# A change to a kernel

A Trainium2 kernel in raw Bass. Each change is traced through the code before it is run; then its result is given, and at the end why.

## The inputs

From the reference program:

~~~python
kernel_name = 'mk_sandwich_d2_jaxref_r4_8460d9'
~~~

The reference program's inputs, by name, type and shape:

~~~text
L0_attn_tokens: float32 [2, 1024, 512]
L0_attn_Wqg: float32 [512, 3072]
L0_attn_Wkv: float32 [512, 3072]
L0_attn_Wo: float32 [2048, 512]
L0_attn_ls_iaw: float32 [16]
L0_attn_ls_hws: float32 [16]
L0_ffn_gate_up_packed: int32 [2816, 64]
L0_ffn_gate_up_scales: float16 [4, 2816]
L0_ffn_down_packed: int32 [512, 176]
L0_ffn_down_scales: float16 [11, 512]
L1_attn_Wq: float32 [512, 512]
L1_attn_Wk: float32 [128, 512]
L1_attn_Wv: float32 [128, 512]
L1_attn_Wo: float32 [512, 512]
L1_ffn_gate_w: float32 [1408, 512]
L1_ffn_up_w: float32 [1408, 512]
L1_ffn_down_w: float32 [512, 1408]
L1_ffn_gate_s: float32 [1408]
L1_ffn_up_s: float32 [1408]
L1_ffn_down_s: float32 [512]
~~~

## The kernel

This version passes the check below. Parts that the changes do not touch are left out, as marked.

~~~python
import math
from collections import namedtuple
from contextlib import ExitStack
import concourse.bass as bass
from concourse import mybir
F32 = mybir.dt.float32
F32R = mybir.dt.float32r
BF16 = mybir.dt.bfloat16
F16 = mybir.dt.float16
I32 = mybir.dt.int32
ALU = mybir.AluOpType
ACT = mybir.ActivationFunctionType
AX = mybir.AxisListType
P = 128
B, N, D = 2, 1024, 512
NT = N // P
KD = D // P
H0, DK, DV = 16, 64, 128
HW = DK + DV
INTER = 1408
KI = INTER // P
G1, GS1, HD1 = 8, 4, 16
C1 = D + 2 * G1 * HD1
LN_EPS, RMS_EPS, NORM_EPS = 1e-5, 1e-6, 1e-12
RSQRT_MAGIC = float(0x5F3759DF)
OTHER = 27 * N
PAIRS = ((0, 0), (0, 1), (1, 0))
def place(t):
    return (t + NT // 2) % NT
class Stage:
    def __init__(self, nc, name):
        self.nc, self.name, self.ctx, self.sems = nc, name, ExitStack(), []
    def __enter__(self):
        return self
# ... lines 35 to 41 stand in the diff
                if i + 1 == len(numbers) or numbers[i + 1] != n + 1:
                    self.nc.sync.sem_clear(range(first, n + 1))
            self.nc.all_engine_barrier()
        return self.ctx.__exit__(*e)
    def part(self, name):
        p = Stage(self.nc, name)
        p.ctx, p.sems = self.ctx, self.sems
        return p
    def sb(self, name, shape, dt=F32):
        return self.ctx.enter_context(self.nc.sbuf_tensor(f"{self.name}_{name}", shape, dt))
    def ps(self, name, shape=(P, 512), dt=F32):
        return self.ctx.enter_context(self.nc.psum_tensor(f"{self.name}_{name}", list(shape), dt))
    def sem(self, name):
        s = self.ctx.enter_context(self.nc.semaphore(f"{self.name}_{name}"))
        self.sems.append(s)
        return s
class Region:
    def __init__(self, nc, base, tag, lo=0):
        self.nc, self.base, self.tag, self.at = nc, base, tag, lo
    def sb(self, name, shape, dt=F32):
        t = self.nc.alloc_sbuf_tensor_at(f"{self.tag}_{name}", shape, dt, offset=self.base + 4 * self.at)
        self.at += math.prod(shape[1:]) * {F32: 4, F32R: 4, I32: 4, F16: 2}[dt] // 4
        return t
class Extra:
    def sync(self, sp, t):
        pass
    def tensor(self, pe, t):
        pass
    def scalar(self, act, t):
        pass
    def vector(self, dve, t):
        pass
class Chain:
    def __init__(self, eng, sem):
        self.eng, self.sem, self.count, self.base = eng, sem, 0, 0
    def __call__(self, ins):
        self.mark(ins)
        self.settle()
    def mark(self, ins):
        ins.then_inc(self.sem, 1)
        self.count += 1
    def settle(self):
        self.eng.wait_ge(self.sem, self.base + self.count)
    def body(self, base):
        self.base, self.count = base, 0
def rsqrt(link, dve, y, x, tmp):
    link(dve.tensor_scalar(y.bitcast(I32), x.bitcast(I32), -0.5, RSQRT_MAGIC, ALU.mult, ALU.add))
    for _ in range(3):
        link(dve.scalar_tensor_tensor(out=tmp, in0=y, scalar=-0.5, in1=x, op0=ALU.mult, op1=ALU.mult))
        link(dve.tensor_tensor(tmp, tmp, y, ALU.mult))
        link(dve.scalar_tensor_tensor(out=y, in0=tmp, scalar=1.5, in1=y, op0=ALU.add, op1=ALU.mult))
RSQRT_LINKS = 10
_S2 = -(0.5 ** (1 / 3))
_S1 = (-_S2 / 2) ** (1 / 3)
_S0 = -((_S1 / 2) ** (1 / 3))
# ... lines 97 to 101 left out
        link(dve.scalar_tensor_tensor(out=tmp, in0=x, scalar=y, in1=y, op0=ALU.mult, op1=ALU.mult))
        link(dve.scalar_tensor_tensor(out=y, in0=tmp, scalar=-3 * scale * scale, in1=y, op0=ALU.add, op1=ALU.mult))
# ... lines 104 to 106 left out
def constants(nc, st, K):
    s_fill, s_ident, s_scal, s_e, s_fillm = (st.sem(n) for n in ("fill", "ident", "scal", "e", "fillm"))
    raw = st.sb("raw", [P, 2, H0])
    with nc.Block() as block:
        @block.sync
        def _(sp):
            for j, name in enumerate(("ls_iaw", "ls_hws")):
                sp.dma_start(raw[:, j, :], K[name].rearrange("(o h) -> o h", o=1).to_broadcast([P, H0])).then_inc(s_scal, 16)
        @block.gpsimd
        def _(pool):
            pool.memset(K["ident"][:], 0.0).then_inc(s_fill, 1)
            pool.wait_ge(s_fill, 1)
# ... lines 119 to 131 left out
        def _(dve):
# ... lines 133 to 136 left out
            link = Chain(dve, s_fill)
# ... lines 138 to 141 left out
class EnterTokens:
    SLOTS = 6
    def __init__(self, st, mem, tr_ps, K, x_in, prefetch=()):
        self.K, self.x_in, self.prefetch, self.tr_ps = K, x_in, prefetch, tr_ps
        self.x = [mem.sb(f"x{i}", [P, D]) for i in range(self.SLOTS)]
# ... lines 147 to 149 left out
        self.s_load = [st.sem(f"load{t}") for t in range(NT)]
        self.s_stat, self.s_hat, self.s_tr, self.s_dve = st.sem("stat"), st.sem("hat"), st.sem("tr"), st.sem("dve")
        self.s_xt_hi, self.s_xt_lo, self.s_prefetch = st.sem("xt_hi"), st.sem("xt_lo"), st.sem("prefetch")
        self.links = 0
    def load(self, sp, t):
        if t >= self.SLOTS:
            sp.wait_ge(self.s_tr, t - self.SLOTS + 1)
        sp.dma_start(self.x[t % self.SLOTS][:], self.x_in(t)).then_inc(self.s_load[t], 16)
# ... lines 158 to 163 left out
    def moments(self, dve, half):
        link = Chain(dve, self.s_dve)
        link.body(self.links)
        tiles = range(half * NT // 2, (half + 1) * NT // 2)
        cols = slice(half * NT // 2, (half + 1) * NT // 2)
        for t in tiles:
            dve.wait_ge(self.s_load[t], 16)
            link.mark(dve.bn_stats(self.stats[:, t, :], self.x[t % self.SLOTS][:]))
        link.settle()
        dve.memset(self.spare[:], 0.0)
        for t in tiles:
# ... lines 175 to 182 left out
    def hat(self, act, t):
        act.wait_ge(self.s_stat, 2 * t // NT + 1)
        x = self.x[t % self.SLOTS]
        act.activation(x[:], x[:], ACT.Identity, bias=self.shift[:, t:t + 1], scale=self.rstd[:, t:t + 1]).then_inc(self.s_hat, 1)
    def transposes(self, pe, t):
# ... lines 188 to 190 left out
        for k in range(KD):
            tr = pe.transpose(self.tr_ps[t % 2][:, k * P:(k + 1) * P], self.x[t % self.SLOTS][:, k * P:(k + 1) * P], self.K["ident"][:])
        tr.then_inc(self.s_tr, 1)
    def xt_hi(self, act, t):
        act.wait_ge(self.s_tr, t + 1)
        act.activation(self.K["xT"][0][:, :, t * P:(t + 1) * P], self.tr_ps[t % 2][:].rearrange("p (k n) -> p k n", k=KD),
                       ACT.Copy).then_inc(self.s_xt_hi, 1)
    def xt_lo(self, dve, t):
        xT, dst = self.K["xT"], slice(t * P, (t + 1) * P)
        dve.wait_ge(self.s_xt_hi, t + 1)
        dve.tensor_tensor(xT[1][:, :, dst], self.tr_ps[t % 2][:].rearrange("p (k n) -> p k n", k=KD),
                          xT[0][:, :, dst].bitcast(F32), ALU.subtract).then_inc(self.s_xt_lo, 1)
# ... lines 203 to 235 left out
def finish_tokens(st, mem, K, x_in, x_out, *, kc, src, w, y_ps, tr_ps=None, norm="layer", y_scale=None, more=True, bufs=None, chunks=None,
# ... lines 237 to 240 left out
    else:
        chunks = ((0, (kc + 1) // 2), ((kc + 1) // 2, kc))
        lhs = [[[mem.sb(f"lhs{c}{part}", [P, chunks[c][1] - chunks[c][0], P], F32R) for part in range(2)]] for c in range(2)]
# ... lines 244 to 257 left out
    s_load, s_store = [st.sem("load0"), st.sem("load1")], [st.sem("store0"), st.sem("store1")]
    s_u, s_new, s_stat, s_hat, s_tr = st.sem("u"), st.sem("new"), st.sem("stat"), st.sem("hat"), st.sem("tr")
    s_lhs_hi, s_lhs_lo, s_mm = st.sem("lhs_hi"), st.sem("lhs_lo"), st.sem("mm")
    s_xt_hi, s_xt_lo, s_dve = st.sem("xt_hi"), st.sem("xt_lo"), st.sem("dve")
# ... lines 262 to 324 left out
    def split_hi(act, t, c):
# ... lines 326 to 329 left out
        act.activation(part_of(t, c)[0][:], source(t, c), ACT.Copy).then_inc(s_lhs_hi, 1)
    def scalar(act):
        def xt_hi(t):
            act.wait_ge(s_tr, t + 1)
            act.activation(xT[0][:, :, t * P:(t + 1) * P], tr_ps[t % 2][:].rearrange("p (k n) -> p k n", k=KD),
                           ACT.Copy).then_inc(s_xt_hi, 1)
# ... lines 336 to 367 left out
    def split_lo(dve, t, c):
        dve.wait_ge(s_lhs_hi, nth[t, c] + 1)
        dve.tensor_tensor(part_of(t, c)[1][:], source(t, c), part_of(t, c)[0][:].bitcast(F32), ALU.subtract).then_inc(s_lhs_lo, 1)
    def vector(dve):
        link = Chain(dve, s_dve)
        def xt_lo(t):
            dst = slice(t * P, (t + 1) * P)
            dve.wait_ge(s_xt_hi, t + 1)
            dve.tensor_tensor(xT[1][:, :, dst], tr_ps[t % 2][:].rearrange("p (k n) -> p k n", k=KD),
                              xT[0][:, :, dst].bitcast(F32), ALU.subtract).then_inc(s_xt_lo, 1)
# ... lines 378 to 456 left out
def layer0_heads(nc, st, mem, K, Wqg, Wkv, fill_ps, sim_ps, agg_ps, wo, out0):
    ident, ident_r, xT, scal, oT = K["ident"], K["ident_r"], K["xT"], K["scal"], K["oT"]
    HALF = NT // 2
# ... lines 460 to 484 left out
    s_wraw, s_whi, s_wlo = st.sem("wraw"), st.sem("whi"), st.sem("wlo")
    s_fill, s_free = st.sem("fill"), st.sem("free")
    s_sim, s_aff, s_attn, s_core = st.sem("sim"), st.sem("aff"), st.sem("attn"), st.sem("core")
    s_sq, s_sums, s_qks, s_vn = st.sem("sq"), st.sem("sums"), st.sem("qks"), st.sem("vn")
    s_th, s_silu, s_gate = st.sem("th"), st.sem("silu"), st.sem("gate")
    s_agg, s_asq, s_n, s_tn, s_o = st.sem("agg"), st.sem("asq"), st.sem("n"), st.sem("tn"), st.sem("o")
    s_hc, s_dve = st.sem("hc"), st.sem("dve")
# ... lines 492 to 503 left out
    def sync(sp):
# ... lines 505 to 512 left out
        sp.wait_ge(s_fill, fill_base(H0 - 2, True) + NT)
# ... lines 514 to 519 left out
    def tensor(pe):
        pe.sem_inc(s_core, 2)
        def project(n, j, base):
# ... lines 523 to 530 left out
            mm.then_inc(s_fill, 1)
        def transposes_qk(n, half, base, fs=(0, 1, 2)):
            pe.wait_ge(s_qks, 2 * n + half + 1)
            for f in fs:
# ... lines 535 to 538 left out
                tr.then_inc(s_fill, 1)
        def transposes_out(n, base):
            pe.wait_ge(s_o, n + 1)
            for f in range(2):
# ... lines 543 to 545 left out
                tr.then_inc(s_fill, 1)
        def similar(n, e, j):
# ... lines 548 to 550 left out
            for c in range(2):
                out, cols = sim_ps[j % 2][:, c * 512:(c + 1) * 512], slice(c * 512, (c + 1) * 512)
# ... lines 553 to 596 left out
    def transposes_last(pe):
        base = fill_base(H0 - 1, True) + OUT
        pe.wait_ge(s_o, H0)
        for f in range(2):
# ... lines 601 to 603 left out
            tr.then_inc(s_fill, 1)
    def scalar(act):
# ... lines 606 to 608 left out
        def weights_hi(n):
            act.wait_ge(s_wraw, 48 * n + 48)
            act.activation(w[0][:], (K["w_raw"] if isinstance(n, int) and n == 0 else w_raw)[:], ACT.Copy).then_inc(s_whi, 1)
        def read_projected(n, j, base):
            if j == 0 and not (isinstance(n, int) and n == 0):
                act.wait_ge(s_vn, n)
            act.wait_ge(s_fill, base + j + 1)
            act.activation(qkvg[:, j, :], fill_ps[j % 2][:, 0:W3], ACT.Copy).then_inc(s_free, 1)
# ... lines 617 to 621 left out
        def read_qk(e, half, base, fs=(0, 1, 2)):
            cols = slice(half * 512, (half + 1) * 512)
            for f in fs:
                dst = (q_hl[e], q_lh[e], k_hl)[f]
                act.wait_ge(s_fill, base + f + 1)
                act.activation(dst[:, cols], fill_ps[(half + f) % 2][:], ACT.Copy).then_inc(s_free, 1)
        def read_out(n, base):
            for f in range(2):
                act.wait_ge(s_fill, base + f + 1)
                act.activation(oT[:, f * HALF:(f + 1) * HALF, bass.ds(n, 1), :].rearrange("p t a n -> p t (a n)"),
                               fill_ps[f][:].rearrange("p (t n) -> p t n", t=HALF), ACT.Copy).then_inc(s_free, 1)
# ... lines 633 to 643 left out
        def sums_out(n):
            act.wait_ge(s_core, NT * n + NT + 2)
            act.activation(agg[:], agg_ps[:], ACT.Copy).then_inc(s_agg, 1)
# ... lines 647 to 722 left out
    def vector(dve):
        dve.sem_inc(s_attn, 2)
        dve.sem_inc(s_sums, 1)
        link = Chain(dve, s_dve)
        def weights_lo(n):
            dve.wait_ge(s_whi, n + 1)
            dve.tensor_tensor(w[1][:], (K["w_raw"] if isinstance(n, int) and n == 0 else w_raw)[:], w[0][:].bitcast(F32),
                              ALU.subtract).then_inc(s_wlo, 1)
# ... lines 731 to 741 left out
        def split_qk(n, half):
            tiles = slice(half * HALF, (half + 1) * HALF)
            link(dve.tensor_tensor(qkn[:], qkvg[:, tiles, 0:SV].rearrange("p t (a d) -> p t a d", a=2),
                                   rn[:, :, 0:2].unsqueeze(3).to_broadcast([P, HALF, 2, DK]), ALU.mult))
            link(dve.tensor_copy(qks[:, tiles, :, 0, :], qkn[:]))
            link(dve.tensor_tensor(qks[:, tiles, :, 1, :], qkn[:], qks[:, tiles, :, 0, :].bitcast(F32), ALU.subtract))
            dve.tensor_copy(qks[:, tiles, :, 2, :], qkn[:]).then_inc(s_qks, 1)
        def values(n, e, half):
            tiles = slice(half * HALF, (half + 1) * HALF)
            ins = dve.tensor_tensor(vn[e][:, tiles, :], qkvg[:, tiles, SV:SG],
                                    rn[:, :, 2:3].to_broadcast([P, HALF, DV]), ALU.mult)
# ... lines 753 to 771 left out
        def out_gate(n, e):
# ... lines 773 to 776 left out
            link(dve.tensor_tensor(gate[e][:], gate[e][:], e_rn[:].unsqueeze(2).to_broadcast([P, NT, DV]), ALU.mult))
# ... lines 778 to 841 left out
class SplitWeights:
    def __init__(self, st, w, src, kc, cols, bufs=4, mem=None):
        self.w, self.src, self.kc, self.BUFS = w, src, kc, bufs
        self.raw = [(mem or st).sb(f"wraw{i}", [P, cols]) for i in range(bufs)]
        self.s_raw = [st.sem(f"sw_raw{i}") for i in range(bufs)]
        self.s_hi, self.s_lo = st.sem("sw_hi"), st.sem("sw_lo")
# ... lines 848 to 854 left out
    def split_hi_one(self, act, k):
        act.wait_ge(self.s_raw[k % self.BUFS], 16 * (k // self.BUFS + 1))
        act.activation(self.w[0][:, k, :], self.raw[k % self.BUFS][:], ACT.Copy).then_inc(self.s_hi, 1)
# ... lines 858 to 860 left out
    def split_lo_one(self, dve, k):
        dve.wait_ge(self.s_hi, k + 1)
        dve.tensor_tensor(self.w[1][:, k, :], self.raw[k % self.BUFS][:], self.w[0][:, k, :].bitcast(F32),
                          ALU.subtract).then_inc(self.s_lo, 1)
# ... lines 865 to 869 left out
class Fp4Weights:
    def __init__(self, st, mem, gu_words, gu_scales, down_words, down_scales, shift):
# ... lines 872 to 880 left out
        self.s_const, self.const_count = st.sem("const"), 16
    def load_constants(self, sp):
        sp.dma_start(self.shift[:], self.shift_dram).then_inc(self.s_const, 16)
    def load_gu(self, sp, raw, s_raw, i):
        sp.dma_start(raw[:].rearrange("p k a o -> p (k a o)"), self.words["gu"][i].unsqueeze(1).to_broadcast([16, 8, KD * 2 * P])).then_inc(s_raw, 16)
        sp.dma_start(self.sc_gu[:], self.gu_scales[i].unsqueeze(0).to_broadcast([P, KD * 2 * P])).then_inc(s_raw, 16)
    def load_down(self, sp, raw, s_raw, i):
        sp.dma_start(raw[:], self.words["down"][i].unsqueeze(1).to_broadcast([16, 8, D])).then_inc(s_raw, 16)
        sp.dma_start(self.sc_down[:], self.down_scales[i].unsqueeze(0).to_broadcast([P, D])).then_inc(s_raw, 16)
# ... lines 890 to 903 left out
class PlainWeights:
    def __init__(self, st, gate_t, up_t, down_t, gate_s, up_s):
# ... lines 906 to 911 left out
        self.s_const, self.const_count = st.sem("const"), 32
# ... lines 913 to 920 left out
class GateUp:
    ITEMS = [(0, 0), (1, 0), (0, 1), (1, 1)] + [(i, c) for i in range(2, KI) for c in range(2)]
    def __init__(self, st, mem, K, W, gu_ps, hT, wd, x_ready=None, sil_mem=None, flip=0):
# ... lines 924 to 926 left out
        self.w = [[mem.sb(f"w{e}{part}", [P, KD, 2, P], F32R) for part in range(2)] for e in range(2)]
# ... lines 928 to 931 left out
        self.s_rawg, self.s_rawd, self.s_valg, self.s_vald = (st.sem(x) for x in ("rawg", "rawd", "valg", "vald"))
        self.s_hig, self.s_hid, self.s_log, self.s_lod = (st.sem(x) for x in ("hig", "hid", "log", "lod"))
        self.s_mm, self.s_sil, self.s_h, self.s_dve = (st.sem(x) for x in ("mm", "sil", "h", "dve"))
# ... lines 935 to 1023 left out
    def value(self, dve, raw, which, s_val):
        link = Chain(dve, self.s_dve)
        link.body(self.links)
        for before in ("gu", "down"):
# ... lines 1028 to 1032 left out
    def lo_gu(self, dve, i):
        dve.wait_ge(self.s_hig, i + 1)
        dve.tensor_tensor(self.w[i % 2][1][:], self.val_gu[:], self.w[i % 2][0][:].bitcast(F32), ALU.subtract).then_inc(self.s_log, 1)
        if self.fp4:
            dve.wait_ge(self.s_log, i + 1)
    def lo_down(self, dve, i):
# ... lines 1039 to 1044 left out
        dve.tensor_tensor(self.wd[1][:, i, :], self.val_down[:], self.wd[0][:, i, :].bitcast(F32), ALU.subtract).then_inc(self.s_lod, 1)
# ... lines 1046 to 1082 left out
class QkvProjection(Extra):
    def __init__(self, st, w_mem, raw_free, K, src, ps, qkv, x_ready):
# ... lines 1085 to 1087 left out
        self.w, self.xT, self.ps, self.qkv, self.x_ready = w, K["xT"], ps, qkv, x_ready
        self.s_mm, self.s_q, self.s_kv = st.sem("mm"), st.sem("q"), st.sem("kv")
# ... lines 1090 to 1101 left out
    def read_q(self, act, t):
        act.wait_ge(self.s_mm, 2 * t + 1)
        act.activation(self.qkv[:, place(t), 0:D], self.ps[t % 2][0][:], ACT.Copy).then_inc(self.s_q, 1)
    def read_kv(self, dve, t):
        dve.wait_ge(self.s_mm, 2 * t + 2)
        dve.tensor_copy(self.qkv[:, place(t), D:C1], self.ps[t % 2][1][:, 0:C1 - D]).then_inc(self.s_kv, 1)
# ... lines 1108 to 1117 left out
        if 1 <= t <= KD:
            self.weights.split_hi_one(act, t - 1)
        for i in self.AT.get(t, ()):
            self.read_q(act, i)
    def vector(self, dve, t):
        if 1 <= t <= KD:
            self.weights.split_lo_one(dve, t - 1)
        for i in self.AT.get(t, ()):
            if i < 4:
                self.read_kv(dve, i)
class GateUpAhead(Extra):
    def __init__(self, gu, first, second, free=None):
        self.gu, self.first, self.second, self.free = gu, first, second, free
    def sync(self, sp, t):
        if t == self.first - 2:
            if self.free:
                self.free(sp)
            self.gu.load_gu(sp, 0)
            self.gu.W.load_constants(sp)
        if t == self.second - (0 if self.free else 2):
            self.gu.load_gu(sp, 1)
    def tensor(self, pe, t):
        if t == NT - 1:
            self.gu.item(pe, 0)
        if t == NT:
            self.gu.item(pe, 1, (0,))
        if t == NT + 1:
            self.gu.item(pe, 1, (1,))
    def scalar(self, act, t):
        if t == self.first:
            self.gu.hi_gu(act, 0)
        if t == self.second:
            self.gu.hi_gu(act, 1)
        if t == NT - 1:
            self.gu.silu(act, 0)
    def vector(self, dve, t):
        if t == self.first:
            self.gu.decode(dve, 0)
            self.gu.lo_gu(dve, 0)
        if t == self.second:
            self.gu.decode(dve, 1)
            self.gu.lo_gu(dve, 1)
        if t == NT:
            self.gu.product(dve, 0)
class OutWeights:
    def __init__(self, st, hi, raw, lo, src):
        self.w, self.raw, self.src = (hi, lo), raw, src
        self.s_raw, self.s_hi, self.s_lo = [st.sem(f"wo_raw{i}") for i in range(H0)], st.sem("wo_hi"), st.sem("wo_lo")
    def load(self, sp, k):
        sp.dma_start(self.raw[:, k, :], self.src[:, k, :]).then_inc(self.s_raw[k], 16)
    def split_hi(self, act, k):
        act.wait_ge(self.s_raw[k], 16)
        act.activation(self.w[0][:, k, :], self.raw[:, k, :], ACT.Copy).then_inc(self.s_hi, 1)
    def split_lo(self, pool, k):
        pool.wait_ge(self.s_hi, k + 1)
# ... lines 1173 to 1178 stand in the diff
    def sync(self, sp, t):
        if t == -1:
            for i in range(EnterTokens.SLOTS):
                self.e.load(sp, i)
        if t == 1:
            self.e.fetch(sp)
        if t == 4:
            for i in range(EnterTokens.SLOTS, NT):
                self.e.load(sp, i)
    def tensor(self, pe, t):
        for i in {2: (0, 1), 3: (2, 3), 6: (4, 5), 7: (6, 7)}.get(t, ()):
            self.e.transposes(pe, i)
    def scalar(self, act, t):
        for i in {2: (0, 1), 3: (2, 3), 6: (4, 5), 7: (6, 7)}.get(t, ()):
            self.e.xt_hi(act, i)
        for i in {1: (0, 1), 2: (2, 3), 5: (4, 5), 6: (6, 7)}.get(t, ()):
            self.e.hat(act, i)
    def vector(self, dve, t):
        for i in {2: (0, 1), 3: (2, 3), 6: (4, 5), 7: (6, 7)}.get(t, ()):
            self.e.xt_lo(dve, i)
        if t == 0:
            self.e.moments(dve, 0)
        if t == 5:
            self.e.moments(dve, 1)
def layer1_heads(nc, st, mem, late, K, qkv_proj, down, fill_ps, p1_ps, p2_ps, sum_ps):
    ident, ident_r, ident_b, mask_q, mask_k = (K[x] for x in ("ident", "ident_r", "ident_b", "mask_q", "mask_k"))
    qkv, ctx = K["qkv"], K["ctx"]
    HALF, BANKS, RING, LAG, TRIPLE = NT // 2, 3, 6, 4, 3
    ROWS, MROW, PAIR = 64, 3 * HD1, 2
    ex = [[mem.sb(f"ex{c}{j}", [P, 512]) for j in range(GS1)] for c in range(RING)]
    qa = [mem.sb(f"qa{e}", [P, NT, PAIR, P], F32R) for e in range(2)]
    ka = [mem.sb(f"ka{e}", [P, NT, P], F32R) for e in range(2)]
    va = [mem.sb(f"va{e}", [P, NT, 32]) for e in range(2)]
    qt = [[late.sb(f"qt{e}{p}", [P, N], F32R) for p in range(PAIR)] for e in range(TRIPLE)]
    kt = [late.sb(f"kt{e}", [P, N], F32R) for e in range(TRIPLE)]
    mx = [mem.sb(f"mx{p}", [P, 2, NT, 2]) for p in range(PAIR)]
    mm_ = mem.sb("m", [P, 2, NT])
    sums = mem.sb("sums", [P, N])
    causal = mem.sb("causal", [P, 512])
    rden = mem.sb("rden", [P, HALF, GS1])
    assert mem.at <= OTHER - NT * C1 and late.at <= 2 * HALF * 2 * N
    s_ka, s_qa, s_va = st.sem("ka"), st.sem("qa"), st.sem("va")
# ... lines 1221 to 1227 stand in the diff
            used = min(512, (i + 1) * P - lo)
            P1.append((i, lo, max(used, 256), used))
    P2 = []
    for h in range(2):
        for k in range(4 * h + 4):
            first = max(0, k * P - h * 512)
            P2.append((h, k, min(first, 256), first))
    SLOTS, NP1 = len(P2), len(P1)
    ORDER = [(s, 0) for s in range(LAG)]
    for s in range(SLOTS):
        ORDER.append((s, 1))
        if s + LAG < SLOTS:
            ORDER.append((s + LAG, 0))
    STEPS = len(ORDER)
    LAST = [ORDER.index((s, 1)) for s in range(SLOTS)]
    assert STEPS == PAIR * NP1
    def weigh_at(n):
        return [s for s in range(SLOTS) if LAST[s] + 3 == n]
    def fills(g):
        out = [(3, "m", g, 1, 0), (5, "m", g, 1, 1)] if g >= 0 else []
        if g >= 1:
            out += [(6, "o", g - 1, 0, 0), (7, "o", g - 1, 0, 1)]
        if g + 1 < G1:
            out += [(9, "q", g + 1, 1, 0), (10, "q", g + 1, 1, 1), (20, "m", g + 1, 0, 0), (22, "m", g + 1, 0, 1)]
        if g < 0:
            out += [(4, "k", 0, 0, 1), (4, "q", 0, 0, 1)]
        if g + 2 < G1:
# ... lines 1255 to 1261 stand in the diff
        AT[x[1] == "o"] += 1
# ... lines 1263 to 1268 stand in the diff
            _, kind, g, p, h = x
            if kind == "k":
                pe.wait_ge(s_ka, g + 2 if g else h + 1)
            if kind == "q":
                pe.wait_ge(s_qa, g + 2 if g else h + 1)
            if kind == "m":
                pe.wait_ge(s_mq, PAIR * g + p + 1)
            if kind == "o":
                pe.wait_ge(s_sum, 2 * g + h + 2)
            n = FILLED[x[1:]]
            if n > 1:
                pe.wait_ge(*FREED[FILL_ORDER[n - 2]])
            for t in range(HALF):
                tile, cols = h * HALF + t, slice(t * P, (t + 1) * P)
                if kind == "k":
                    tr = pe.transpose(fill_ps[:, cols].bitcast(F32R), ka[g % 2][:, place(tile), :], ident_r[:])
                elif kind == "o":
                    tr = pe.transpose(fill_ps[:, cols], sums[:, tile * P:(tile + 1) * P], ident[:])
                else:
                    tr = pe.transpose(fill_ps[:, cols].bitcast(F32R), qa[g % 2][:, place(tile), p, :], ident_r[:])
            tr.then_inc(s_fill, 1)
        def pass1(g, p, c):
            i, lo, n, used = P1[c]
            if c == 0:
                pe.wait_ge(*FREED["q", g, p, 0 if g == 0 and p == 0 else 1])
            if c == EARLY and g == 0 and p == 0:
                pe.wait_ge(*FREED["q", 0, 0, 1])
            for h in range(2):
                at = 2 * (NP1 * (PAIR * g + p) + c) + h
                rows = slice(ROWS * h, ROWS * h + MROW)
                pe.wait_ge(s_max, at + 1)
                mm = pe.matmul(p1_ps[at % BANKS][:, 0:n], qt[g % TRIPLE][p][rows, i * P:(i + 1) * P],
                               kt[g % TRIPLE][rows, lo:lo + n], start=True, stop=True)
                mm.then_inc(s_p1, 1)
        def pass2(g, n):
            s, p = ORDER[n]
            h2, k, lo, first = P2[s]
            diag = k * P - h2 * 512
            if s == 0:
                pe.wait_ge(*FREED["m", g, p, 0])
            if s == HALF:
                pe.wait_ge(*FREED["m", g, p, 1])
            if diag >= 0:
                for h in range(2):
                    at = 2 * (STEPS * g + n) + h
                    pe.wait_ge(s_exp, at + 1)
                    pe.matmul(p2_ps[at % BANKS][:, diag:diag + P], ident_b[:], mask_k[:], start=True, stop=False, skip_group_check=True)
            for h in range(2):
                at = 2 * (STEPS * g + n) + h
                rows = slice(ROWS * h, ROWS * h + ROWS)
                pe.wait_ge(s_exp, at + 1)
                pe.matmul(p2_ps[at % BANKS][:, lo:512], kt[g % TRIPLE][rows, k * P:(k + 1) * P],
                          qt[g % TRIPLE][p][rows, h2 * 512 + lo:(h2 + 1) * 512], start=(diag < 0), stop=True,
                          skip_group_check=True).then_inc(s_p2, 1)
        def weigh(g, s):
# ... lines 1324 to 1326 left out
            if s == 0:
                pe.wait_ge(s_va, g + 2)
            pe.wait_ge(s_exp, 2 * (STEPS * g + LAST[s]) + 2 + BANKS)
            for j in range(GS1):
                mm = pe.matmul(sum_ps[32 * j:32 * j + 32, first:512], va[g % 2][:, place(k), :],
                               ex[s % RING][j][:, first:512], start=(k == 0), stop=(k == 4 * h + 3))
            mm.then_inc(s_av, 1)
        def turn(g):
            todo = fills(g)
            for n in range(STEPS):
                for x in todo:
                    if x[0] == n:
                        fill(x)
                if g >= 0:
                    pass2(g, n)
                if g + 1 < G1 and (g >= 0 or n >= EARLY):
                    pass1(g + 1, n // NP1, n % NP1)
                if g >= 0:
                    for s in weigh_at(n):
                        weigh(g, s)
                if g >= 1:
                    for s in weigh_at(n + STEPS):
                        weigh(g - 1, s)
        qkv_proj.project(pe, 5)
        for x in FIRST:
            fill(x)
        pe.wait_ge(down.s_xt_lo, NT)
        pass1(0, 0, 0)
        pass1(0, 0, 1)
        qkv_proj.project(pe, 6)
        pass1(0, 0, 2)
        pass1(0, 0, 3)
        qkv_proj.project(pe, 7)
        for g in range(-1, G1):
            turn(g)
        for n in range(3):
            for s in weigh_at(n + STEPS):
                weigh(G1 - 1, s)
        for x in TAIL:
            fill(x)
    def scalar(act):
        act.sem_inc(s_exp, BANKS)
        act.sem_inc(s_sum, 1)
        def read_fill(x):
            _, kind, g, p, h = x
            act.wait_ge(s_fill, FILLED[x[1:]])
            cols = slice(h * 512, (h + 1) * 512)
            dst = kt[g % TRIPLE] if kind == "k" else qt[g % TRIPLE][p]
            act.activation(dst[:, cols], fill_ps[:], ACT.Copy).then_inc(s_free, 1)
        def exps(g, n):
            s, p = ORDER[n]
            h2, k, lo, first = P2[s]
            for h in range(2):
                at = 2 * (STEPS * g + n) + h
                act.wait_ge(s_p2, at + 1)
# ... lines 1382 to 1387 stand in the diff
                act.wait_ge(s_fill, FILLED["o", g - 1, 0, h])
            act.activation(sums[:, h * 512:(h + 1) * 512], sum_ps[:], ACT.Copy).then_inc(s_sum, 1)
        def turn(g):
            todo = fills(g)
            for n in range(STEPS):
                for x in todo:
                    if x[0] == n and x[1] != "o":
                        read_fill(x)
                if g >= 1 and n == 3:
# ... lines 1397 to 1402 stand in the diff
        for p in range(2):
            act.wait_ge(down.s_store[p], 16 * (NT // 2))
        for x in FIRST:
            read_fill(x)
        qkv_proj.read_q(act, 6)
        qkv_proj.read_q(act, 7)
        for g in range(-1, G1):
            turn(g)
        sums_out(G1 - 1, 1)
    def gpsimd(pool):
        link = Chain(pool, s_pool)
        def pads():
            pool.wait_ge(down.s_lhs_lo, 2 * NT)
            for e in range(2):
                spare = ka[e][:].rearrange("p t (h r) -> p t h r", h=2)
                link(pool.memset(spare[:, :, :, MROW:ROWS].bitcast(F32), 0.0))
                link(pool.memset(spare[:, :, :, MROW:MROW + 2].bitcast(F32), -1.0))
                link(pool.memset(qa[e][:].rearrange("p t a (h r) -> p (t a h) r", h=2)[:, :, MROW:ROWS].bitcast(F32), 0.0))
# ... lines 1421 to 1450 stand in the diff
        qkv_proj.read_kv(dve, 4)
        for p in range(PAIR):
# ... lines 1453 to 1458 stand in the diff
                at = 2 * (NP1 * (PAIR * g + p) + c) + h
                dve.wait_ge(s_p1, at + 1)
                scores, best = p1_ps[at % BANKS][:, 0:used], mx[p][:, h, place(i), lo // 512:lo // 512 + 1]
                if i * P < lo + used:
                    dve.tensor_tensor_reduce(out=scores, in0=scores, in1=causal[:, 512 - used:512], scale=1.0, scalar=-3.0e38,
                                             op0=ALU.add, op1=ALU.max, accum_out=best).then_inc(s_max, 1)
                else:
                    dve.tensor_reduce(best, scores, AX.X, ALU.max).then_inc(s_max, 1)
            if c == NP1 - 1:
                q2 = qa[g % 2][:, :, p, :].rearrange("p t (h r) -> p h t r", h=2)
                dve.wait_ge(s_max, 2 * NP1 * (PAIR * g + p + 1) + BANKS)
                link(dve.tensor_tensor(mm_[:], mx[p][:, :, :, 0], mx[p][:, :, :, 1], ALU.max))
                link(dve.tensor_copy(q2[:, :, :, MROW], mm_[:]))
                dve.tensor_tensor(q2[:, :, :, MROW + 1], mm_[:], q2[:, :, :, MROW].bitcast(F32), ALU.subtract).then_inc(s_mq, 1)
                dve.wait_ge(s_mq, PAIR * g + p + 1)
        def output(x):
            _, _, g, _, h = x
            dve.wait_ge(s_fill, FILLED[x[1:]])
            y = fill_ps[:].rearrange("p (t j c) -> p t j c", t=HALF, j=GS1)
            link(dve.reciprocal(rden[:], y[:, :, :, HD1]))
            dst = ctx[:, h * HALF:(h + 1) * HALF, g * GS1 * HD1:(g + 1) * GS1 * HD1].rearrange("p t (j d) -> p t j d", j=GS1)
            dve.tensor_tensor(dst, y[:, :, :, 0:HD1], rden[:].unsqueeze(3).to_broadcast([P, HALF, GS1, HD1]), ALU.mult).then_inc(s_freeo, 1)
            dve.wait_ge(s_freeo, 2 * g + h + 1)
        def turn(g):
            todo = fills(g)
            for n in range(STEPS):
# ... lines 1485 to 1490 stand in the diff
        maxima(0, 0, 0)
        maxima(0, 0, 1)
        qkv_proj.read_kv(dve, 6)
        maxima(0, 0, 2)
        maxima(0, 0, 3)
        qkv_proj.read_kv(dve, 7)
        for g in range(-1, G1):
            turn(g)
        for x in TAIL:
            output(x)
    return tensor, scalar, gpsimd, vector
class OutTokens:
    def __init__(self, st, K, x_in, x_out, ctx, chi, clo, w, weights, y_ps, tr_ps, x_sb, gu):
        self.K, self.x_in, self.x_out, self.ctx, self.chi, self.clo = K, x_in, x_out, ctx, chi, clo
        self.w, self.weights, self.y_ps, self.tr_ps, self.u, self.gu = w, weights, y_ps, tr_ps, x_sb, gu
        self.new = [st.sb(f"new{i}", [P, D]) for i in range(2)]
        self.spare = st.sb("spare", [P, 1])
        self.stats, self.mv = st.sb("stats", [P, NT, 6]), [st.sb(f"mv{i}", [P, NT, 2]) for i in range(2)]
        self.rstd, self.shift = ([st.sb(f"{x}{i}", [P, NT]) for i in range(2)] for x in ("rstd", "shift"))
        self.var, self.tmp = st.sb("var", [P, NT]), st.sb("tmp", [P, NT])
        self.s_load, self.s_store = [st.sem(f"load{t}") for t in range(NT)], [st.sem(f"store{p}") for p in range(2)]
        self.s_ctr, self.s_chi, self.s_clo, self.s_mm = (st.sem(x) for x in ("ctr", "chi", "clo", "mm"))
        self.s_u, self.s_new, self.s_stat, self.s_hat = (st.sem(x) for x in ("u", "new", "stat", "hat"))
        self.s_tr, self.s_xt_hi, self.s_xt_lo, self.s_dve = (st.sem(x) for x in ("tr", "xt_hi", "xt_lo", "dve"))
    def sync(self, sp):
        def load(t):
            sp.dma_start(self.u[t][:], self.x_in(t)).then_inc(self.s_load[t], 16)
        self.weights.load(sp)
        for t in range(NT // 2):
            load(t)
        self.gu.load_gu(sp, 0)
        self.gu.W.load_constants(sp)
        for t in range(NT // 2, NT):
            load(t)
        self.gu.load_gu(sp, 1)
        for t in range(NT):
            sp.wait_ge(self.s_new, t + 1)
            sp.dma_start(self.x_out(t), self.new[t % 2][:]).then_inc(self.s_store[t % 2], 16)
    def stored(self, sp):
        for p in range(2):
            sp.wait_ge(self.s_store[p], 16 * (NT // 2))
    def tensor(self, pe):
        def ctx_transposes(t):
            if t >= 2:
                pe.wait_ge(self.s_clo, t - 1)
            for k in range(KD):
                tr = pe.transpose(self.tr_ps[t % 2][:, k * P:(k + 1) * P], self.ctx[:, t, k * P:(k + 1) * P], self.K["ident"][:])
            tr.then_inc(self.s_ctr, 1)
        def product(t):
            pe.wait_ge(self.s_clo, t + 1)
            if t >= len(self.y_ps):
                pe.wait_ge(self.s_u, t - len(self.y_ps) + 1)
            for k in range(KD):
                if t == 0:
                    self.weights.ready(pe, k)
# ... lines 1546 to 1570 left out
    def scalar(self, act):
        def ctx_hi(t):
            act.wait_ge(self.s_ctr, t + 1)
            act.activation(self.chi[:, :, t * P:(t + 1) * P], self.tr_ps[t % 2][:].rearrange("p (k n) -> p k n", k=KD), ACT.Copy).then_inc(self.s_chi, 1)
# ... lines 1575 to 1583 left out
        def xt_hi(t):
            act.wait_ge(self.s_tr, t + 1)
            act.activation(self.K["xT"][0][:, :, t * P:(t + 1) * P], self.tr_ps[t % 2][:].rearrange("p (k n) -> p k n", k=KD),
                           ACT.Copy).then_inc(self.s_xt_hi, 1)
# ... lines 1588 to 1609 left out
    def vector(self, dve):
        link = Chain(dve, self.s_dve)
        def ctx_lo(t):
            cols = slice(t * P, (t + 1) * P)
            dve.wait_ge(self.s_chi, t + 1)
            dve.tensor_tensor(self.clo[:, :, cols], self.tr_ps[t % 2][:].rearrange("p (k n) -> p k n", k=KD),
                              self.chi[:, :, cols].bitcast(F32), ALU.subtract).then_inc(self.s_clo, 1)
        def xt_lo(t):
            xT, cols = self.K["xT"], slice(t * P, (t + 1) * P)
            dve.wait_ge(self.s_xt_hi, t + 1)
            dve.tensor_tensor(xT[1][:, :, cols], self.tr_ps[t % 2][:].rearrange("p (k n) -> p k n", k=KD),
                              xT[0][:, :, cols].bitcast(F32), ALU.subtract).then_inc(self.s_xt_lo, 1)
# ... lines 1622 to 1624 left out
        def root(half, which):
            lo = half * NT // 2
            cols = slice(lo, lo + 4)
# ... lines 1628 to 1672 left out
def program(nc, T, out, stages=99):
    ctx = ExitStack()
    with ctx:
        def sb(name, shape, dt=F32):
            return ctx.enter_context(nc.sbuf_tensor(name, shape, dt))
        K = {"ident": sb("ident", [P, P]), "ident_r": sb("ident_r", [P, P], F32R), "ident_b": sb("ident_b", [P, P], BF16),
# ... lines 1679 to 1682 left out
        X = nc.sbuf_base - 4 * H0 * N
# ... lines 1684 to 1694 left out
        for b in range(B):
# ... lines 1696 to 1700 left out
            with Stage(nc, "layer0" + tag) as st:
                heads_st, out_st, gu_st, down_st, qkv_st = (st.part(x + tag) for x in ("heads0", "out0", "gu0", "down0", "qkv1"))
                late_st = st.part("heads1" + tag)
# ... lines 1704 to 1711 left out
                def at(lo, part, base=Y):
                    return Region(nc, base, part + tag, lo)
# ... lines 1714 to 1718 left out
                lhs = [[[at(18432 + part * 1024, "out0").sb(f"lhs0{part}", [P, 8, P], F32R) for part in range(2)]],
                       [[at(20480 + part * 1024, "out0").sb(f"lhs1{part}", [P, 7, P], F32R) for part in range(2)]],
                       [[at(22528 + i * 256 + part * P, "out0").sb(f"lhs2{i}{part}", [P, 1, P], F32R) for part in range(2)] for i in range(2)]]
# ... lines 1722 to 1736 left out
                K["qkv"] = at(OTHER - NT * C1, "qkv1").sb("qkv", [P, NT, C1])
                qkv = QkvProjection(qkv_st, at(0, "qkv1", X), lambda sp: sp.wait_ge(gu.s_mm, 4 * KI), K, T["Wqkv1"], gu_ps, K["qkv"],
                                    lambda pe, t: pe.wait_ge(down.s_xt_lo, t + 1))
                down = finish_tokens(down_st, at(low.at, "down0", X), K, tile_of(mid[0], b), tile_of(mid[1], b), kc=KI, src=hT, w=wd, norm="rms",
                                     y_ps=y_ps, tr_ps=tr_ps, w_ready=gu.down_ready, src_ready=gu.h_ready, extra=qkv)
                late = Region(nc, X, "heads1" + tag, LATE)
                heads1 = layer1_heads(nc, late_st, at(0, "heads1"), late, K, qkv, down, y_ps[0], [y_ps[1], *tr_ps], [*gu_ps[1], gu_ps[0][0]], gu_ps[0][1])
# ... lines 1744 to 1782 left out
            with Stage(nc, "ffn1" + tag) as st:
                out_st, gu_st, down_st = st.part("out1" + tag), st.part("gu1" + tag), st.part("down1" + tag)
# ... lines 1785 to 1800 left out
                ds, s_ds = down_st.sb("down_s", [P, D]), down_st.sem("ds")
                if b + 1 < B:
                    enter = EnterTokens(st.part("in" + "ab"[b + 1]), Region(nc, X, "in" + "ab"[b + 1], SPARE), tr_ps, K, tile_of(x0, b + 1), first_head)
# ... lines 1804 to 1814 left out
                with nc.Block() as block:
                    @block.sync
                    def _(sp):
                        out1.sync(sp)
                        sp.dma_start(ds[:], T["down_s"].unsqueeze(0).to_broadcast([P, D])).then_inc(s_ds, 16)
# ... lines 1820 to 1856 left out
def kernel(**inputs):
# ... lines 1858 to 1862 left out
    T = {k: nc.dram_tensor(f"in_{k}", arrays[k].shape, mybir.dt.from_np(arrays[k].dtype), kind="ExternalInput").ap() for k in _IN}
# ... lines 1864 to 1867 left out
~~~

## The check

Each version is built for the chip and then run in the instruction-level simulator with its race detector on. The run must end, and the outputs must be finite and agree with the reference within bounds. A version can fail by a data race, a semaphore race, a deadlock, NaN or inf, wrong values, a read of memory that it has not written, or a refusal by the build. The simulator fills memory that was never written with NaN and refuses most reads of bytes that still belong to an earlier tile. The race detector takes semaphore waits and drains, with what follows from them, as order. Queue order serves between TensorE's matmuls and transposes, except in the row-tile case below; on another engine it does not order a compute instruction's write after an earlier compute instruction's read, whatever the distance. It also counts as data races, when nothing orders them, two engines on one PSUM bank and 32-partition quadrant, reads included; two matmuls from different row tiles of one tiling mode into one bank and quadrant; and two Pool instructions in which different Q7 cores both read or both write the same 16 partitions, the cores being counted from each operand's start partition. A wait on an engine's compute instruction covers its earlier compute instructions. Most reads of SBUF or PSUM bytes last written under another tensor's name are refused, padding included.

## Change 1, to the kernel above

~~~diff
--- before.py
+++ after.py
@@ -35,7 +35,6 @@
     def __exit__(self, *e):
         if e[0] is None:
             numbers = sorted(s.num for s in self.sems)
-            print(self.name,numbers)
             for i, n in enumerate(numbers):
                 if i == 0 or numbers[i - 1] != n - 1:
                     first = n
@@ -1173,6 +1172,7 @@
         pool.tensor_tensor(self.w[1][:, k, :], self.raw[:, k, :], self.w[0][:, k, :].bitcast(F32), ALU.subtract).then_inc(self.s_lo, 1)
     def ready(self, pe, k):
         pe.wait_ge(self.s_lo, k + 1)
+Build = namedtuple("Build", "ks vs qs k2 q4 part")
 class EnterAhead(Extra):
     def __init__(self, e):
         self.e = e
@@ -1221,7 +1221,7 @@
     s_fill, s_free, s_freeo = st.sem("fill"), st.sem("free"), st.sem("freeo")
     s_p1, s_max, s_mq = st.sem("p1"), st.sem("max"), st.sem("mq")
     s_p2, s_exp, s_av, s_sum = st.sem("p2"), st.sem("exp"), st.sem("av"), st.sem("sum")
-    s_dve, s_pool = st.sem("dve"), st.sem("pool")
+    s_dve, s_pool, s_copy = st.sem("dve"), st.sem("pool"), st.sem("copy")
     P1 = []
     for i in range(NT):
         for lo in range(0, (i + 1) * P, 512):
@@ -1255,7 +1255,7 @@
             out += [(14, "k", g + 2, 0, 0), (15, "k", g + 2, 0, 1), (17, "q", g + 2, 0, 0), (18, "q", g + 2, 0, 1)]
         return sorted(out)
     FIRST = [(0, "k", 0, 0, 0), (0, "q", 0, 0, 0)]
-    EARLY = 4
+    EARLY, PADS = 4, 10
     TAIL = [(0, "o", G1 - 1, 0, 0), (0, "o", G1 - 1, 0, 1)]
     FILLED, FREED, AT = {}, {}, [0, 0]
     for x in FIRST + [y for g in range(-1, G1) for y in fills(g)] + TAIL:
@@ -1263,6 +1263,14 @@
         FILLED[x[1:]] = sum(AT)
         FREED[x[1:]] = (s_freeo if x[1] == "o" else s_free, AT[x[1] == "o"])
     FILL_ORDER = sorted(FILLED, key=FILLED.get)
+    def views(g, tiles):
+        ks = qkv[:, tiles, D + g * HD1:D + (g + 1) * HD1].unsqueeze(2).to_broadcast([P, tiles.stop - tiles.start, 2, HD1])
+        vs = qkv[:, tiles, D + G1 * HD1 + g * HD1:D + G1 * HD1 + (g + 1) * HD1]
+        qs = qkv[:, tiles, g * GS1 * HD1:(g + 1) * GS1 * HD1].rearrange("p t (j d) -> p t j d", j=GS1)
+        k2 = ka[g % 2][:, tiles, :].rearrange("p t (h r) -> p t h r", h=2)
+        q4 = qa[g % 2][:, tiles].rearrange("p t a (h r) -> p t (a h) r", h=2)
+        return Build(ks, vs, qs, k2, q4, [slice(i * HD1, (i + 1) * HD1) for i in range(3)])
+    ALL = slice(0, NT)
     def tensor(pe):
         pe.sem_inc(s_av, RING)
         def fill(x):
@@ -1382,6 +1390,22 @@
                 act.wait_ge(s_av, SLOTS * g + s + 1)
                 act.activation(ex[s % RING][2 * p + h][:, first:512], p2_ps[at % BANKS][:, first:512], ACT.Exp,
                                scale=HD1 ** -0.5).then_inc(s_exp, 1)
+        def copies_k(g):
+            if g >= 2:
+                act.wait_ge(s_fill, FILLED["m", g - 2, 1, 1])
+            else:
+                act.wait_ge(s_pool, PADS)
+            v = views(g, ALL)
+            act.activation(v.k2[:, :, :, v.part[0]], v.ks, ACT.Copy).then_inc(s_copy, 1)
+            act.activation(v.k2[:, :, :, v.part[2]], v.ks, ACT.Copy).then_inc(s_copy, 1)
+        def copies_q(g):
+            v = views(g, ALL)
+            act.activation(v.q4[:, :, :, v.part[0]], v.qs, ACT.Copy).then_inc(s_copy, 1)
+            act.activation(v.q4[:, :, :, v.part[1]], v.qs, ACT.Copy).then_inc(s_copy, 1)
+        def copy_v(g):
+            if g >= 2:
+                act.wait_ge(s_av, SLOTS * (g - 1) + RING)
+            act.activation(va[g % 2][:, :, 0:HD1], views(g, ALL).vs, ACT.Copy).then_inc(s_va, 1)
         def sums_out(g, h):
             act.wait_ge(s_av, SLOTS * g + (HALF if h == 0 else SLOTS) + RING)
             if g >= 1:
@@ -1397,6 +1421,12 @@
                     sums_out(g - 1, 1)
                 if g >= 0 and n == LAST[HALF - 1] + 4:
                     sums_out(g, 0)
+                if g + 2 < G1 and n == 7:
+                    copies_k(g + 2)
+                if g + 2 < G1 and n == 9:
+                    copies_q(g + 2)
+                if 0 <= g < G1 - 1 and n == 4:
+                    copy_v(g + 1)
                 if g >= 0:
                     exps(g, n)
         qkv_proj.read_q(act, 5)
@@ -1421,30 +1451,19 @@
                 link(pool.memset(va[e][:], 0.0))
                 link(pool.memset(va[e][:, :, HD1:HD1 + 1], 1.0))
         def build(g, tiles):
-            ks = qkv[:, tiles, D + g * HD1:D + (g + 1) * HD1].unsqueeze(2).to_broadcast([P, tiles.stop - tiles.start, 2, HD1])
-            vs = qkv[:, tiles, D + G1 * HD1 + g * HD1:D + G1 * HD1 + (g + 1) * HD1]
-            qs = qkv[:, tiles, g * GS1 * HD1:(g + 1) * GS1 * HD1].rearrange("p t (j d) -> p t j d", j=GS1)
-            k2 = ka[g % 2][:, tiles, :].rearrange("p t (h r) -> p t h r", h=2)
-            q4 = qa[g % 2][:, tiles].rearrange("p t a (h r) -> p t (a h) r", h=2)
-            part = [slice(i * HD1, (i + 1) * HD1) for i in range(3)]
-            link(pool.tensor_copy(k2[:, :, :, part[0]], ks))
-            pool.tensor_copy(k2[:, :, :, part[2]], ks)
-            pool.tensor_tensor(k2[:, :, :, part[1]], ks, k2[:, :, :, part[0]].bitcast(F32), ALU.subtract).then_inc(s_ka, 1)
-            link(pool.tensor_copy(q4[:, :, :, part[0]], qs))
-            pool.tensor_copy(q4[:, :, :, part[1]], qs)
-            pool.tensor_tensor(q4[:, :, :, part[2]], qs, q4[:, :, :, part[0]].bitcast(F32), ALU.subtract).then_inc(s_qa, 1)
-            if g >= 2:
-                pool.wait_ge(s_av, SLOTS * (g - 1) + RING)
-            pool.tensor_copy(va[g % 2][:, tiles, 0:HD1], vs).then_inc(s_va, 1)
+            v = views(g, tiles)
+            link(pool.tensor_copy(v.k2[:, :, :, v.part[0]], v.ks))
+            pool.tensor_copy(v.k2[:, :, :, v.part[2]], v.ks)
+            pool.tensor_tensor(v.k2[:, :, :, v.part[1]], v.ks, v.k2[:, :, :, v.part[0]].bitcast(F32), ALU.subtract).then_inc(s_ka, 1)
+            link(pool.tensor_copy(v.q4[:, :, :, v.part[0]], v.qs))
+            pool.tensor_copy(v.q4[:, :, :, v.part[1]], v.qs)
+            pool.tensor_tensor(v.q4[:, :, :, v.part[2]], v.qs, v.q4[:, :, :, v.part[0]].bitcast(F32), ALU.subtract).then_inc(s_qa, 1)
+            pool.tensor_copy(va[g % 2][:, tiles, 0:HD1], v.vs).then_inc(s_va, 1)
         pads()
         for h in range(2):
             pool.wait_ge(qkv_proj.s_q, HALF * (h + 1))
             pool.wait_ge(qkv_proj.s_kv, HALF * (h + 1))
             build(0, slice(HALF * (1 - h), HALF * (2 - h)))
-        for g in range(1, G1):
-            if g >= 2:
-                pool.wait_ge(s_fill, FILLED["m", g - 2, 1, 1])
-            build(g, slice(0, NT))
     def vector(dve):
         link = Chain(dve, s_dve)
         dve.sem_inc(s_max, BANKS)
@@ -1453,6 +1472,14 @@
             link(dve.memset(mx[p][:], -3.0e38))
         dve.memset(causal[:, 0:512 - P], 0.0)
         link(dve.tensor_copy(causal[:, 512 - P:512], mask_q[:]))
+        def low_k(g):
+            dve.wait_ge(s_copy, 4 * (g - 1) + 2)
+            v = views(g, ALL)
+            dve.tensor_tensor(v.k2[:, :, :, v.part[1]], v.ks, v.k2[:, :, :, v.part[0]].bitcast(F32), ALU.subtract).then_inc(s_ka, 1)
+        def low_q(g):
+            dve.wait_ge(s_copy, 4 * g)
+            v = views(g, ALL)
+            dve.tensor_tensor(v.q4[:, :, :, v.part[2]], v.qs, v.q4[:, :, :, v.part[0]].bitcast(F32), ALU.subtract).then_inc(s_qa, 1)
         def maxima(g, p, c):
             i, lo, n, used = P1[c]
             for h in range(2):
@@ -1485,6 +1512,10 @@
                 for x in todo:
                     if x[0] == n and x[1] == "o":
                         output(x)
+                if g + 2 < G1 and n == 9:
+                    low_k(g + 2)
+                if g + 2 < G1 and n == 11:
+                    low_q(g + 2)
                 if g + 1 < G1 and (g >= 0 or n >= EARLY):
                     maxima(g + 1, n // NP1, n % NP1)
         qkv_proj.read_kv(dve, 5)
~~~

### Trace

1. Hunks in order.
 - The `print` in `__exit__` goes, and a `Build` namedtuple is added.
 - `s_copy` is a new semaphore on `st`; `PADS = 10` is new.
 - `views` holds the slices of `qkv`, `ka[g % 2]` and `qa[g % 2]` that `build` used to form.
 - ACT gains `copies_k`, `copies_q` (4 increments of `s_copy` per group) and `copy_v` (`s_va`), called at n = 7, 9 and 4.
 - Pool `build` keeps group 0 only. Its loop over g = 1..7 goes, with the waits on `s_fill` for "m" and on `s_av`.
 - DVE gains `low_k` (`s_ka`) at n = 9 and `low_q` (`s_qa`) at n = 11.

2. Constants. P1 has 4 + 4·2 = 12 entries, so NP1 = 12. P2 has 4 + 8 = 12, so SLOTS = 12 and STEPS = 24. ORDER opens with four pass-0 slots, so LAST[0] = 4, LAST[3] = 10 and LAST[11] = 23. `pads` has three links on `ka`/`qa` and two on `va` per e, so 5·2 = 10, which matches `PADS`. Later links only raise `s_pool` further.

3. Operands. `v.ks` is [P, 8, 2, 16] with a zero step, `v.qs` is [P, 8, 4, 16] and `v.vs` is [P, 8, 16]. Each has at most three free dims, and all are in SBUF, which ACT and DVE both read and write. Output types stay those of the buffers: `ka`/`qa` F32R, `va` F32. The two SBUF inputs of `low_k` and `low_q` both start at partition 0. Nothing here suggests a refusal.

4. Does ACT read `qkv` before DVE has written its k columns? `copies_k(1)` runs in turn -1 at n = 7 and waits only for `s_pool` 10. At n = 4 of that turn, however, ACT did `read_fill` of ("k",0,0,1), whose PE fill does `pe.wait_ge(s_ka, g + 2 if g else h + 1)`, that is 2. The second `s_ka` increment comes from Pool after `pool.wait_ge(qkv_proj.s_kv, HALF * (h + 1))` with 8. That chain orders all eight tiles of k and v, and `s_q` 8 in the same place orders the q columns.

5. Reuse of `ka` and `qa`. For g = 2, ACT in turn 0 at n = 7 does `act.wait_ge(s_fill, FILLED["m", g - 2, 1, 1])`. PE issues that fill at n = 5 of turn 0, after the k and q fills of group 0. TensorE matmuls complete in program order, as the Trainium skill's tensor engine page says, so those reads are finished. DVE's part follows from `s_copy`. For g = 7 (turn 5) the "m" fill of group 5 plays the same part. `pads` on `ka[1]` and `qa[1]` are covered by `s_pool` 10.

6. Counts of `s_copy`. Group 1 gives 2 after k and 4 after q; `low_k(1)` waits 4·0 + 2 = 2 and `low_q(1)` waits 4. Group 4 needs 14 and 16, group 7 needs 26 and 28, and ACT supplies exactly that. All increments come from ACT, one queue in order.

7. `s_ka` and `s_qa` now have two incrementing engines. Can DVE's increment reach the semaphore before Pool's second one and meet the PE wait for 2? `low_k(1)` waits on `s_copy`, which ACT increments after the `read_fill` at n = 4, which needed `s_ka` 2 already. The same holds for `s_qa`, since ("q",0,0,1) at n = 4 waits 2. Pool's two are thus always first, and the fill of group 1 waits for 3.

8. Deadlock. In turn g the k fills of g + 2 stand at PE n = 14 and 15, while `low_k` stands at DVE n = 9 and the ACT copies at n = 7. With three banks PE runs about a step and a half ahead of ACT and DVE. DVE at n = 9 needs ACT past exps 6, which needs PE's pass2 at n = 6, which needs only earlier work of ACT and DVE. DVE at n = 11 needs ACT n = 9, likewise supplied. `copy_v(g + 1)` at n = 4 needs `s_av` 12g + 6; the last weigh of group g - 1 is at PE n = 23 + 3 - 24 = 2 of turn g, and `sums_out` at ACT n = 3 already waited for that value. No cycle appears.

9. `s_va`: is the handover from Pool to ACT ordered too? Pool's `build(0, ...)` increments it twice, and `pool.tensor_copy(va[g % 2][:, tiles, 0:HD1], v.vs).then_inc(s_va, 1)` is the last instruction of each build, after the `s_ka` and `s_qa` increments. ACT's `copy_v(1)` runs in turn 0 at n = 4, and for g = 1 the branch `if g >= 2` skips its wait. What has ACT seen of Pool by then? `s_pool` 10 (pads), and through PE the values `s_ka` 2 and `s_qa` 2. A wait covers earlier instructions of that engine, not the va copy issued afterwards. The build's own links on `s_pool` also precede the va copy.

10. Could some other path close it? The only printed wait on `s_va` is `pe.wait_ge(s_va, g + 2)` in `weigh(g, 0)`. For group 0 that runs on PE at n = LAST[0] + 3 = 7 of turn 0. ACT at n = 4 needs `s_p2` only for exps up to n = 3, which PE supplies before n = 7. DVE sees Pool only through the same `s_pool` and `s_ka`/`s_qa` chains. So ACT's first increment is unordered with Pool's second.

11. Consequence: the PE wait for 2 can be met by Pool's first increment plus ACT's, instead of by Pool's two. Pool's second build, over tiles 0..3 of `va[0]`, might then still be under way while `weigh(0, 0)` reads tile `place(0)` = 4, and later weighs read the others without a further wait. Before the change every `s_va` increment came from Pool in order, so 2 could mean only the two builds. In time Pool probably finishes early, so values would be right, but no wait states that order.

12. The rest of `va`. `copy_v(1)` writes `va[1]`, zeroed by pads and ordered by `s_pool` 10. `copy_v(2)` waits for `s_av` 18, so group 0's weighs are done; the waits for 3 and more then have Pool's increments behind them. No other place fails.

13. Weighing: copies, low parts and counts hold, and no NaN, deadlock or refusal is in sight. The fault is structural: two engines increment `s_va` with no order between Pool's second and ACT's first increment, under a wait for 2. The data race on `va[0]` would follow from it, so the forecast is a semaphore race on `s_va`.

Verdict before the run: it fails with a semaphore race (chance of passing: 10 in 100).

### Result

The version failed with a data race.

~~~text
RaceCondition: Single-core race (core 0)
READ(heads1a_va0_439) without proper synchronization with prior op WRITE(heads1a_va0_439) which is Pool instruction #36, but this READ is only synchronized with Pool instructions through #35.
Prior Instruction I-12902 :  PL TensorCopy out=[dt.float32@heads1a_va0_439_set:[[256, 128], [32, 4], [1, 16]]] in=[dt.float32@qkv1a_qkv_394_set+640:[[6144, 128], [768, 4], [1, 16]]]  update:S[heads1a_va]++1
Current Instruction I-4524 :  PE Matmult wait:S[heads1a_exp]>=45 out=[dt.float32@heads0a_fill1_set:[[512, 32], [1, 512]]] in=[dt.float32@heads1a_ex20_419_set:[[512, 128], [1, 512]], dt.float32@heads1a_va0_439_set:[[256, 128], [1, 32]]] start_tensor_calc=False stop_tensor_calc=False tile_size=(128, 32) tile_position=(0, 0) 
~~~

## Trying a fix

Steps 9 to 11 found this fault, under another label. Pool #36 (I-12902) is the second `va[0]` copy, with `heads1a_va++1`; the `va0` read I-4524 on PE is covered only through #35. `copy_v(1)` must increment `s_va` after Pool's two; its wait belongs there.

~~~diff
--- before.py
+++ after.py
@@ -1406,4 +1406,6 @@
             if g >= 2:
                 act.wait_ge(s_av, SLOTS * (g - 1) + RING)
+            else:
+                act.wait_ge(s_va, 2)
             act.activation(va[g % 2][:, :, 0:HD1], views(g, ALL).vs, ACT.Copy).then_inc(s_va, 1)
         def sums_out(g, h):
~~~

ACT's first increment of `s_va` now follows both of Pool's, so the PE wait for 2 can mean only the two builds, and later counts stay 3 to 9. Pool's builds need only projections finished earlier, so the new wait closes no cycle. The `s_ka` and `s_qa` handovers are ordered through the fills at n = 4. What remains is a fault in another place that this one hid. Chance of passing: 88 in 100.

The patched version passed the check.

The run passed, so the wait for 2 before ACT's first `s_va` increment cures the fault; no chip ran it. ACT can no longer copy `va[1]` before Pool's second `va[0]` copy ends. The cause's "must" is too strong: a semaphore of its own for ACT's copies would also do. The forecast's "need only projections" is false: `pads()` first waits `down.s_lhs_lo`. No other printed place needs mending.

## Why change 1 failed

The deciding rule comes from the code and the message: a count orders a producer's instruction only if the count cannot be reached without an increment from that instruction, from a later compute instruction of its engine, or from an instruction ordered after one of these. Before the change all of `s_va` came from Pool, in order, and that protected the reads of `va[0]`.

On a chip nothing else orders the pair: the GPSIMD page of the Trainium skill says completion gates whatever waits on the instruction's semaphore. A late copy would be read stale, though Pool has long finished in likely timing (not run).

The trace in hindsight. Steps 9 to 11 found the fault; step 13 went wrong in naming it: "the forecast is a semaphore race on `s_va`". It treated the count as what would be reported and the `va[0]` access as a consequence, though step 11 had said that later weighs read the other tiles without a further wait. Step 11 named only `weigh(0, 0)` and tile 4, which the first build wrote, and did not say which later weigh reads tiles 0 to 3. Walking P2 on gives slot 8, k = 4, tile `place(4)` = 0, weighed after LAST[8] = 20: the first read of the second build's bytes, with no further `s_va` wait. The message names that weigh: its wait for `heads1a_exp` 45 is 2·20 + 2 + 3.

Step 12 also makes a false claim: "the waits for 3 and more then have Pool's increments behind them", but group 0's weighs passed only the wait for 2, and `s_av` 18 adds nothing about Pool. So `copy_v(2)` overwriting `va[0]` was unordered with Pool's copy too, and 3 could be Pool's first plus two from ACT (not reported, not run). The patched version closes both, since `copy_v(1)` waits for 2 and `copy_v(2)` follows it on ACT.

To carry over. When part of a producer's work moves to another engine but keeps the old semaphore, check that no wait that must cover the old engine's increments can be met by the new engine's in their place. It cannot if the new engine's increments are ordered after all the old engine's, or after that wait. If it can, follow each reader of the old engine's bytes, since the fault can be reported there as a data race.
